# A change to a kernel

A Trainium2 kernel in raw Bass. Each change is traced through the code before it is run; then its result is given, and at the end why.

## The inputs

From the reference program:

~~~python
kernel_name = 'mk_gnn_resnorm_d4_gnn_r16_5b4d64'
~~~

The reference program's inputs, by name, type and shape:

~~~text
x: float32 [3125, 256]
src: int32 [100000]
dst: int32 [100000]
edge_attr_4: float32 [100000, 4]
edge_attr_8: float32 [100000, 8]
edge_weight: float32 [100000]
node_vec: float32 [3125]
L0_gnn_Wq: float32 [256, 256]
L0_gnn_bq: float32 [256]
L0_gnn_Wk: float32 [256, 256]
L0_gnn_bk: float32 [256]
L0_gnn_Wv: float32 [256, 256]
L0_gnn_bv: float32 [256]
L0_gnn_Wt: float32 [2, 8]
L0_gnn_bt: float32 [8]
L0_gnn_Wo: float32 [256, 256]
L0_gnn_bo: float32 [256]
L1_gnn_w1_s: float32 [64, 64]
L1_gnn_w1_v: float32 [64, 64]
L1_gnn_wsc_s: float32 [64, 64]
L1_gnn_wsc_v: float32 [64, 64]
L1_gnn_w2_s: float32 [128, 64]
L1_gnn_w2_v: float32 [128, 64]
L1_gnn_fc_w1: float32 [8, 64]
L1_gnn_fc_w2: float32 [64, 64]
L1_gnn_fc_w3: float32 [64, 256]
L1_gnn_g_s: float32 [64]
L1_gnn_g_v: float32 [64]
L2_gnn_Wq: float32 [256, 256]
L2_gnn_bq: float32 [256]
L2_gnn_Wk: float32 [256, 256]
L2_gnn_bk: float32 [256]
L2_gnn_Wv: float32 [256, 256]
L2_gnn_bv: float32 [256]
L2_gnn_Wo: float32 [256, 256]
L2_gnn_bo: float32 [256]
L3_gnn_W1: float32 [256, 256]
L3_gnn_b1: float32 [256]
L3_gnn_W2: float32 [256, 256]
L3_gnn_b2: float32 [256]
~~~

## The kernel

This version passes the check below. Parts that the changes do not touch are left out, as marked.

~~~python
from contextlib import ExitStack
import numpy as np
import concourse.bass as bass
from concourse import mybir
F32 = mybir.dt.float32
I32 = mybir.dt.int32
BF16 = mybir.dt.bfloat16
ALU = mybir.AluOpType
ACT = mybir.ActivationFunctionType
AX = mybir.AxisListType
P = 128
N_NODES = 3125
N_EDGES = 100000
D = 256
H = 8
DH = D // H
HC = DH + 1
AC = H * HC
MUL = 64
EC = 784
# ... lines 21 to 23 left out
NB = NT + 1
PAD_KEY = NB * P - 1
Q = 4
ME = Q * P
NM = (E_PAD + NB * (ME - 1)) // ME
U = 4
NM += -NM % U
NMA = NM + 6
NEG = -1.0e30
# ... lines 33 to 35 left out
    def __init__(self, i, off, before=0, per=U):
        self.i, self.off, self.before, self.per = i, off, before, per
        self.u, self.v = off % per, off % 2
    def done(self, lag=0):
        return self.i * self.per + (self.off + 1 + CREDIT - lag + self.before)
# ... lines 41 to 51 left out
    def wait(self, n=None):
        self.e.wait_ge(self.sem, self.i * self.per + (self.n if n is None else n))
# ... lines 54 to 63 left out
def gnn_kernel(nc, io, out):
    ctx = ExitStack()
    with ctx:
# ... lines 67 to 70 left out
        def dram(name, shape, dt=F32):
            return nc.dram_tensor(name, shape, dt, kind="Internal").ap()
        WD, WS = 3, 16
        TT = NMA * Q
        recs = {"d": dram("rec_d", [P * TT, WD]), "s": dram("rec_s", [P * TT, WS])}
# ... lines 76 to 82 left out
        ident = sb("ident", [P, P])
        ones = sb("ones", [P, P])
        x_sb = sb("x_sb", [P, NB, D])
        qz = sb("qz", [P, NB, D])
        acc_raw = sb("acc", [P, NB, AC + D])
        qp = acc_raw[:, :, AC:AC + D].bitcast(BF16)
        m_run = sb("m_run", [P, NB, H])
        jmap = {"d": sb("jmap_d", [1, NMA], I32), "s": sb("jmap_s", [1, NMA], I32)}
        deg = sb("deg", [P, NB])
        rec = {"d": sb("rec_sb_d", [P, U, Q, WD + 1]), "s": sb("rec_sb_s", [P, U, Q, WS])}
        all_d = sb("all_d", [P, TT, WD])
# ... lines 94 to 96 left out
        work = sb("work", [P, 2432])
        tri = work[:, 0:P]
        small = sb("small", [P, 640])
        wts = sb("wts", [P, 3 * 2 * D])
        rows = sb("rows", [P, 3 * D])
# ... lines 102 to 105 left out
        def S(name):
            if name not in sems:
                sems[name] = sem(name)
            return sems[name]
        T = nc.tensor
        V = nc.vector
        A = nc.scalar
        G = nc.gpsimd
        s_bar = sem("s_bar")
        the_vchain = Chain(None, S("c_vector"))
        def vchain(e):
            the_vchain.e = e
            return the_vchain
        bars = [0]
        programs = {k: [] for k in ("sync", "gpsimd", "scalar", "vector", "tensor")}
        def phase(**fns):
            bars[0] += 1
            meet = 5 * bars[0]
            for name, todo in programs.items():
                todo.append((fns.get(name), meet))
# ... lines 126 to 166 left out
        RH = 8
# ... lines 168 to 187 left out
        def consts_sync(e):
            s_in = S("s_in_d")
            e.dma_start(key_i, io["dst_key"]).then_inc(s_in, 16)
            e.dma_start(idxs["d"], io["src_idx"]).then_inc(s_in, 16)
            e.dma_start(ew, io["edge_weight"]).then_inc(s_in, 16)
# ... lines 193 to 215 left out
        phase(sync=consts_sync, vector=consts_vector, gpsimd=consts_gpsimd)
        def sort(k):
            key_in, idx_in = (io["dst_key"], io["src_idx"]) if k == "d" else (io["src_key"], io["dst_idx"])
# ... lines 219 to 221 left out
            s_mask, s_cnt, s_mac, s_pre, s_part, s_at, s_took = (S(f"s_sort_{n}") for n in (
                "mask", "cnt", "mac", "pre", "part", "at", "took"))
            one, each = (1, 0) if k == "d" else (2, NB)
            halves_ = [slice(h * HE, (h + 1) * HE) for h in range(2)]
# ... lines 226 to 231 stand in the diff
                c = vchain(e)
                e.wait_ge(s_in, 16 * n_in)
                c(V.tensor_scalar(tmp_i, key_i, 7, None, ALU.arith_shift_right))
# ... lines 235 to 241 left out
                if k == "s":
                    c(V.memset(by_src[:, :, EC:], 0.0))
# ... lines 244 to 248 left out
                c(V.tensor_scalar(tot_i, upto[:, EC - 1:EC], float(ME - 1), None, ALU.add))
# ... lines 250 to 254 left out
                e.sem_inc(s_mac, 1)
# ... lines 256 to 277 left out
                e.sem_inc(s_part, 1)
# ... lines 279 to 303 left out
            def totals(e):
# ... lines 305 to 323 left out
        def write_by_dst():
# ... lines 325 to 328 left out
            def fill_ring(e):
                e.wait_ge(S("s_pos_d"), 1)
                def turn(i, at_i):
                    for h in range(2):
                        if at_i is not None:
                            e.wait_ge(slot_of[h], at_i * (16 * RH) + 16 * RH)
                        at = i * (2 * RH) + h * RH
                        for w, col in parts:
# ... lines 337 to 339 left out
                            A.activation(o, col[:, bass.ds(at, RH)], ACT.Copy).then_inc(S("s_ring_d"), 1)
                        A.activation(pring[:, h * RH:(h + 1) * RH], pos_i[:, bass.ds(at, RH)], ACT.Copy)\
                            .then_inc(S("s_ring_d"), 1)
# ... lines 343 to 345 left out
            def scatter(e):
                per = len(parts) + 1
                e.wait_ge(S("s_fill"), 16 * 2 * FILLS)
                with e.Fori(0, EC // (2 * RH)) as i:
                    for h in range(2):
                        e.wait_ge(S("s_ring_d"), i * (2 * per) + (h + 1) * per)
                        e.sem_inc(S("s_gp"), 1)
# ... lines 353 to 357 left out
                for h in range(2):
                    e.wait_ge(slot_of[h], 16 * RH * (EC // (2 * RH)))
            return fill_ring, scatter
        def write_by_src():
# ... lines 362 to 373 left out
            def attrs(e, at, g):
                e.dma_start(rr[:, of(g), :], io["edge_attrs"][:, bass.ds(at, size[g]), :]).then_inc(came[g], 16)
# ... lines 376 to 396 left out
            def write(e, i, u):
                e.wait_ge(filled, i * U + u + 1)
                e.sem_inc(S("s_gp"), 1)
# ... lines 400 to 409 left out
        def first_projection():
            s_w, s_go, s_qz = sem("p0_w"), sem("p0_go"), sem("p0_qz")
# ... lines 412 to 417 left out
            def sync(e):
                for n, x in enumerate("qkv"):
                    e.dma_start(w[:, :, n * D:(n + 1) * D],
                                io[f"L0_gnn_W{x}"].rearrange("(c p) n -> p c n", p=P)).then_inc(s_w, 16)
                    e.dma_start(rows[:, n * D:(n + 1) * D],
                                io[f"L0_gnn_b{x}"].partition_broadcast(P)).then_inc(s_w, 16)
# ... lines 424 to 428 left out
            def tensor(e):
                e.wait_ge(s_go, 1)
# ... lines 431 to 451 left out
            def vector(e):
# ... lines 453 to 455 left out
                e.sem_inc(s_go, 1)
# ... lines 457 to 462 left out
                for j in range(NB):
# ... lines 464 to 468 left out
                    V.tensor_tensor(qz[:, j, :], ps[:, 2 + 2 * (j % 2), 0:D], rows[:, 0:D], ALU.add).then_inc(s_qz, 1)
                    V.tensor_tensor(kv[:, j % 2, :], ps[:, 3 + 2 * (j % 2), :], rows[:, D:3 * D], ALU.add)\
# ... lines 471 to 485 stand in the diff
        def stages(tag, *names, credit=CREDIT):
            made = {}
            for n in names:
                made[n] = sem(f"{tag}_{n}")
                credits.append((made[n], credit))
            return made
        def row_bcast(src):
            return src.partition_broadcast(P)
# ... lines 494 to 499 left out
        def project(tag, n_chunks, zin, loads, groups, evac, out_dma=None, prepare=None, prep_ws=None,
# ... lines 501 to 509 left out
            def load(e):
# ... lines 511 to 566 left out
            def vector(e):
# ... lines 568 to 574 left out
                e.sem_inc(s_ready, 1)
# ... lines 576 to 600 left out
        def rstd(e, c, s_act, n, stat, scale, tmp):
            c(V.tensor_scalar(tmp, stat, scale, LN_EPS, ALU.mult, ALU.add))
            c.wait()
            e.sem_inc(s_act[0], 1)
# ... lines 605 to 608 left out
        def layernorm(tag, before=None, after=None, roots=()):
# ... lines 610 to 613 left out
            todo = list(roots) + [tmp]
            base = roots_done[0]
            roots_done[0] += len(todo)
            def vector(e):
# ... lines 618 to 629 left out
                for j in range(NB):
                    c(V.tensor_scalar(x_sb[:, j, :], x_sb[:, j, :], mv[:, j, 0:1], mv[:, j, 1:2],
                                      ALU.subtract, ALU.mult))
# ... lines 633 to 635 left out
            def scalar(e):
                for n, t in enumerate(todo):
# ... lines 638 to 640 left out
        s_gather = [sem(f"gathered{u}") for u in range(2 * U)]
        rounds_gathered = [0] * (2 * U)
        def gathers(slots, macros):
            before = list(rounds_gathered)
            for m in range(macros):
                rounds_gathered[m % slots] += 16 * Q
            return before
        def macro_loops(ahead, first, body, after=None, start=0, side=None):
            def go(e):
                for m in range(ahead):
                    first(e, Macro(0, m))
                if side and side[0]:
                    side[0](e)
# ... lines 654 to 666 left out
        def attention(L, k, table):
            timed = L == 0
            only = ("ln", "mt", "dg", "mb", "td", "tx", "warm") if timed else ("s3", "st", "sp", "me")
            s = stages(f"a{L}", "rec", "oh", "tr", "oht", "qx", "prod", "mq", "f", "ef", "p", "pv", "sum", "flush", *only)
            if not timed:
                s_hm, s_hr = sem(f"a{L}_hm"), sem(f"a{L}_hr")
                credits.append((s_hr, 3))
            s_rec = [None] * U if timed else [sem(f"a{L}_rec{u}") for u in range(U)]
            s_go = sem(f"a{L}_go")
            cB = sem(f"a{L}_cB")
            AHEAD = 3
            START = 1
            side = write_by_src() if timed else {}
            gathered = gathers(U, NM + START + AHEAD)
            acc = acc_raw[:, :, 0:AC]
            r_sb = rec[k]
            oht = xs
            prod = big[:, 0:Q * D].rearrange("p (q c) -> p q c", q=Q)
            pvb = big[:, Q * D:Q * D + 2 * Q * AC].rearrange("p (u q c) -> p u q c", u=2, q=Q)
            col = lambda a, n: small[:, a:a + n]
# ... lines 687 to 691 left out
            mr = small[0:H, 200:201]
            warm = small[:, 280:281]
            dg = small[0:H, 208:216]
            r1 = col(224, 32)
            s3 = small[:, 288:336].bitcast(BF16)
            st3 = small[:, 336:400].bitcast(BF16)
            nh = [work[:, c:c + 256].bitcast(BF16) for c in (2048, 1024)]
            sel = small[:, 400:416].bitcast(BF16)
            bigI = work[:, 2304:2368].bitcast(BF16)
            identb = work[:, 2368:2432].bitcast(BF16)
            w0, w1, bt4 = rows[:, 0:8], rows[:, 8:16], rows[:, 16:48]
            bank7 = ps[:, 7, :]
            psQ = [ps[:, 1 + 2 * v * timed:3 + 2 * v * timed, :].rearrange("p b c -> p (b c)")
                   for v in range(2)]
            psO = [ps[:, 5 + v if timed else 3, 0:AC] for v in range(2)]
            times = bank7[:, 280:280 + 3 * Q].rearrange("p (q t) -> p q t", t=3)
            tp = rows[:, 64:64 + 3 * NB // 2].bitcast(BF16).rearrange("p (j t) -> p j t", t=3)
            tps = small[:, 256:268].rearrange("p (q t) -> p q t", t=3)
            turned = ps[:, 0, 0:Q * P // 2].bitcast(BF16)
            q_lag, o_lag = (2, 2) if timed else (1, 1)
            r = recs["s"].rearrange("(p m q) w -> m p (q w)", p=P, q=Q)
            def record(e, m):
                at = e.snap(m.index() * Q)
                e.wait_ge(s["mq"], m.done(U))
                A.activation(r_sb[:, m.u, :, 0:WD], all_d[:, bass.ds(at, Q), :], ACT.Copy)
                A.activation(r_sb[:, m.u, :, WD], all_d[:, bass.ds(at, Q), 1], ACT.Relu, scale=NEG)\
                    .then_inc(s["rec"], 1)
            def have_record(e, m):
                if timed:
# ... lines 721 to 723 left out
            def sync_a(e, m):
                at = e.snap(m.index())
                e.wait_ge(s["prod"], m.done(U))
                e.dma_start(r_sb[:, m.u, :, :].rearrange("p q w -> p (q w)"),
# ... lines 728 to 742 stand in the diff
            def pool_a(e, m):
                have_record(e, m)
                e.wait_ge(s["pv"], m.done(U))
                e.sem_inc(S("s_gp"), 1)
                for q in range(Q):
                    e.indirect_dma_start(
                        out=gat[:, m.u, q, :], out_offset=None, in_=table,
                        in_offset=bass.IndirectOffsetOnAxis(ap=r_sb[:, m.u, q, 0:1].bitcast(I32), axis=0),
                    ).then_inc(s_gather[m.u], 16)
            def pool(e):
                side_work = side.get("gpsimd")
                if timed:
                    macro_loops(AHEAD, pool_a, lambda e, M: pool_a(e, M(AHEAD)), start=START, side=side_work)(e)
                else:
                    def turn(e, M):
                        pool_a(e, M(AHEAD))
                        e.wait_ge(s_gather[M(0).u], M(0).turns(64) + gathered[M(0).u])
                        weight_values(e, M(0), G)
                    macro_loops(AHEAD, pool_a, turn, start=START)(e)
            def transposes(e, m):
                e.wait_ge(s["oh"], m.done())
                e.wait_ge(s["oht"], m.done(1))
                for q in range(Q):
                    last = T.transpose(turned[:, q * P:(q + 1) * P], top(oh[:, m.u, q, :]), identb)
                last.then_inc(s["tr"], 1)
            def queries(e, m, some=range(Q), j=None):
# ... lines 769 to 772 left out
                for q in some:
                    to = psQ[m.v][:, q * D:(q + 1) * D]
                    if timed:
                        last = T.matmul(to, oht[:, m.v, q * P:(q + 1) * P], qz[:, bass.ds(j, 1), :],
# ... lines 777 to 779 left out
                    T.matmul(to, o, qp[:, bass.ds(j, 1), 0:D], start=True, stop=False)
# ... lines 781 to 793 left out
            def maxima(e, m, z=None, ahead=None):
                if timed:
                    e.wait_ge(s["mq"], m.done())
                    T.transpose(bank7[0:H, 16:16 + P], mq, ident[:, :]).then_inc(s["mt"], 1)
# ... lines 798 to 800 left out
                    T.matmul(bank7[:, 144:144 + H], ones[0:H, :], dg, start=True, stop=True).then_inc(s["mb"], 1)
                else:
                    j = bucket(e, ahead)
                    e.wait_ge(s["s3"], m.done())
                    T.transpose(bank7[0:96, 192:256].bitcast(BF16), s3, identb).then_inc(s["st"], 1)
                    e.wait_ge(s["sp"], m.done())
                    for h in range(H):
                        e.wait_ge(s_hr, m.i * (U * H) + (m.off * H + h + 1))
# ... lines 809 to 812 left out
                    for q in range(Q):
                        last = T.matmul(bank7[:, 152 + q * H:160 + q * H], oht[:, m.v, q * P:(q + 1) * P], mn,
                                        start=True, stop=True)
                    last.then_inc(s["me"], 1)
            def sums(e, m, some=range(Q)):
# ... lines 818 to 823 left out
                if some[-1] == Q - 1:
                    last.then_inc(s["sum"], 1)
            def node_scores(h, b, v):
                for q in range(Q):
                    c = q * H + h
                    T.matmul(ps[:, b, q * P:(q + 1) * P], sel[0:96, c:c + 1].to_broadcast([96, P]),
# ... lines 830 to 836 stand in the diff
                queries(e, Macro(0, 0))
                transposes(e, Macro(0, 1))
                if timed:
                    node_times(e, Macro(0, 1))
                if timed:
# ... lines 842 to 849 left out
                def turn(e, M):
                    if timed:
# ... lines 852 to 862 left out
            def evac(e, m):
                e.wait_ge(s["tr"], m.done())
                e.wait_ge(s["qx"] if timed else s["me"], m.done(2))
                if not timed:
# ... lines 867 to 874 left out
            def act(e, m):
                if not timed:
# ... lines 877 to 879 left out
                e.wait_ge(s["sum"], m.done(2))
                A.activation(pvb[:, m.v, :, :].rearrange("p q (h c) -> p q h c", c=HC)[:, :, :, DH],
# ... lines 882 to 891 stand in the diff
                    log_times(e, Macro(0, 0))
                    preload(e, Macro(0, 0))
# ... lines 894 to 900 left out
                def turn(e, M):
                    if timed:
# ... lines 903 to 911 left out
            def one_hot(e, m, q):
                if q == 0:
                    have_record(e, m)
                    e.wait_ge(s["sum"], m.done(U))
# ... lines 916 to 943 left out
            def score_timed(c, e, a, z, nxt, b, y):
# ... lines 945 to 973 left out
                V.tensor_scalar(dg, ident[0:H, 0:H], mr, None, ALU.mult).then_inc(s["dg"], 1)
# ... lines 975 to 988 left out
            def score_plain(c, e, a, _z, nxt, _b, y):
# ... lines 990 to 1005 left out
                V.tensor_tensor(s3[:, 64:96], r1, s3[:, 32:64], ALU.subtract).then_inc(s["s3"], 1)
# ... lines 1007 to 1009 left out
                for h in range(H):
                    e.wait_ge(s_hm, a.i * (U * H) + (a.off * H + h + 1))
# ... lines 1012 to 1014 left out
                e.wait_ge(s_hr, a.i * (U * H) + (a.off * H + H + 3))
# ... lines 1016 to 1024 left out
            def multiply(e, m):
                e.wait_ge(s_gather[m.u], m.turns(64) + gathered[m.u])
                V.tensor_tensor(prod, psQ[m.v].rearrange("p (q c) -> p q c", q=Q), gat[:, m.u, :, 0:D],
                                ALU.mult).then_inc(s["prod"], 1)
            def weight_values(e, m, engine=V):
                e.wait_ge(s["p"], m.done())
                pw = pvb[:, m.v, :, :].rearrange("p q (h c) -> p q h c", c=HC)
                gv = gat[:, m.u, :, D:2 * D].rearrange("p q (h c) -> p q h c", c=DH)
                engine.tensor_tensor(pw[:, :, :, 0:DH], gv, pw[:, :, :, DH:HC].to_broadcast([P, Q, H, DH]),
                                ALU.mult).then_inc(s["pv"], 1)
            def rescale(c, e, m, j):
                aj = acc[:, bass.ds(j, 1), :].rearrange("p a (h c) -> p (a h) c", c=HC)
                e.wait_ge(s["ef"], m.done())
                e.wait_ge(s["flush"], m.done(1))
                return c(V.tensor_tensor(aj, aj, bcast(ff[m.v], 2, [P, H, HC]), ALU.mult))
            def add_sums(c, e, m, j, k_fl):
                aj = acc[:, bass.ds(j, 1), :].rearrange("p a (h c) -> p (a h) c", c=HC)
                c.wait(k_fl)
                e.wait_ge(s["sum"], m.done())
# ... lines 1044 to 1077 stand in the diff
                    for q in range(Q):
                        one_hot(e, Macro(0, m), q)
                if timed:
                    for _ in times_1(cc, e, Macro(0, 0)):
# ... lines 1082 to 1095 left out
            phase(sync=sync, gpsimd=pool, scalar=scalar, tensor=tensor, vector=dve)
        cc_per = {0: 16, 2: 7}
        def attention_by_node(table):
            s = stages("a2", "far", "oh", "tr", "oht", "qx", "prod", "s3", "st", "sp", "mq", "me", "f", "ef", "p",
                       "pv", "sum", "rs", "flush")
            s_hm, s_hr = sem("a2_hm"), sem("a2_hr")
            credits.append((s_hr, 3))
            s_rec = [sem(f"a2_rec{u}") for u in range(U)]
            gathered = gathers(U, U + 1 + NM)
            s_go = sem("a2_go")
            cB = sem("a2_cB")
            PAIRS = H // 2
            acc = acc_raw[:, :, 0:AC]
            r_sb = rec["s"]
            oht = [work[:, u * 512:(u + 1) * 512] for u in range(U)]
            nh = [wts[:, u * 256:(u + 1) * 256].bitcast(BF16) for u in range(U)]
            st3 = [wts[:, 1024 + v * 256:1280 + v * 256].bitcast(BF16) for v in range(2)]
            prod = big[:, 0:Q * D].rearrange("p (q c) -> p q c", q=Q)
            pvb = big[:, Q * D:Q * D + 2 * Q * AC].rearrange("p (u q c) -> p u q c", u=2, q=Q)
            away = big[:, 3136:3648].rearrange("p (q n) -> p q n", q=Q)
            col = lambda a, n: small[:, a:a + n]
# ... lines 1117 to 1121 left out
            sel = col(456, 4).bitcast(BF16)
            sel_f = col(464, 8)
            bigI = work[:, 2304:2368].bitcast(BF16)
            identb = work[:, 2368:2432].bitcast(BF16)
# ... lines 1126 to 1138 left out
            def gather(e, m):
                e.wait_ge(s_rec[m.u], m.turns(16))
                e.wait_ge(s["pv"], m.done(U))
                e.sem_inc(S("s_gp"), 1)
                for q in range(Q):
# ... lines 1144 to 1146 left out
                    ).then_inc(s_gather[m.u], 16)
            def weight_values(e, m):
                e.wait_ge(s_gather[m.u], m.turns(64) + gathered[m.u])
                e.wait_ge(s["p"], m.done())
                pw = pvb[:, m.v, :, :].rearrange("p q (h c) -> p q h c", c=HC)
                gv = gat[:, m.u, :, D:2 * D].rearrange("p q (h c) -> p q h c", c=DH)
                G.tensor_tensor(pw[:, :, :, 0:DH], gv, pw[:, :, :, DH:HC].to_broadcast([P, Q, H, DH]),
                                ALU.mult).then_inc(s["pv"], 1)
            def pool_turn(e, M):
                weight_values(e, M(0))
                gather(e, M(U))
            def pool(e):
                G.memset(acc, 0.0).then_inc(S("zeroed"), 1)
                macro_loops(U, gather, pool_turn, start=1)(e)
            def bucket(e, m):
                return e.value_load(jmap["s"][0:1, bass.ds(m.index(), 1)], min_val=0, max_val=NB - 1)
            def turn_one_hots(e, m):
                e.wait_ge(s["oh"], m.done())
                e.wait_ge(s["oht"], m.done(1))
                e.wait_ge(s["sp"], m.done(2))
                for q in range(Q):
                    last = T.transpose(turned[:, q * P:(q + 1) * P], top(oh[:, m.u, q, :]), identb)
                last.then_inc(s["tr"], 1)
            def queries(e, m):
# ... lines 1171 to 1173 left out
                for q in range(Q):
                    o = top(oht[m.u][:, q * P:(q + 1) * P])
                    to = psQ[:, q * D:(q + 1) * D]
                    T.matmul(to, o, qp[:, bass.ds(j, 1), 0:D], start=True, stop=False)
                    T.matmul(to, o, qp[:, bass.ds(j, 1), D:2 * D], start=False, stop=False)
                    last = T.matmul(to, o, top(qz[:, bass.ds(j, 1), :]), start=False, stop=True)
# ... lines 1180 to 1206 left out
            def sums(e, m, some):
# ... lines 1208 to 1212 left out
                if some[-1] == Q - 1:
                    last.then_inc(s["sum"], 1)
# ... lines 1215 to 1226 left out
            def tensor(e):
                m = [Macro(0, n) for n in range(3)]
                e.wait_ge(s_go, 1)
# ... lines 1230 to 1236 left out
                node_scores(e, m[0], 1)
                queries(e, m[2])
                tensor_turn(e, lambda lag: Macro(0, lag), start=True)
# ... lines 1240 to 1250 stand in the diff
                A.activation(nh[m.u], turned, ACT.Identity, scale=-1.0, bias=1.0)
                A.activation(oht[m.u], turned, ACT.Copy).then_inc(s["oht"], 1)
            def keep_scores(e, m):
                e.wait_ge(s["st"], m.done())
                A.activation(st3[m.v][0:24, :], scores, ACT.Copy).then_inc(s["sp"], 1)
            def exponents(e, m):
                e.wait_ge(s["f"], m.done())
                e.wait_ge(s["sum"], m.done(2))
                A.activation(pvb[:, m.v, :, :].rearrange("p q (h c) -> p q h c", c=HC)[:, :, :, DH],
# ... lines 1260 to 1266 left out
            def scalar(e):
                m = [Macro(0, n) for n in range(3)]
                e.wait_ge(s_go, 1)
# ... lines 1270 to 1277 left out
            def multiply(e, m):
                e.wait_ge(s_gather[m.u], m.turns(64) + gathered[m.u])
# ... lines 1280 to 1286 left out
            def split_scores(c, e, m, k):
# ... lines 1288 to 1291 left out
                V.tensor_tensor(t[:, :, 2, :], t[:, :, 1, :], top(t[:, :, 1, :]), ALU.subtract).then_inc(s["s3"], 1)
# ... lines 1293 to 1299 left out
            def add_sums(e, m, j):
                e.wait_ge(s["rs"], m.done())
                e.wait_ge(s["sum"], m.done())
# ... lines 1303 to 1332 left out
            def vector(e):
# ... lines 1334 to 1342 left out
                e.sem_inc(s_go, 1)
# ... lines 1344 to 1400 left out
        def softmax_over_edges():
# ... lines 1402 to 1405 left out
            part = small[:, 8:16]
            rz = small[:, 16:24]
            def vector(e):
# ... lines 1409 to 1411 left out
                V.tensor_tensor(Fv, m_run[:, 0:NT, :], bcast(gmax, 1, [P, NT, H]), ALU.subtract).then_inc(S("n0_f"), 1)
# ... lines 1413 to 1415 left out
                V.tensor_reduce(part, den.rearrange("p j h -> p h j"), AX.X, ALU.add).then_inc(S("n0_f"), 1)
# ... lines 1417 to 1426 left out
            def tensor(e):
                e.wait_ge(S("n0_f"), 2)
                T.matmul(ps[:, 7, 0:H], ones[:, :], part, start=True, stop=True).then_inc(S("n0_z"), 1)
# ... lines 1430 to 1434 left out
        phase(vector=v_ln, scalar=a_ln)
        INV_SQRT3 = 3.0 ** -0.5
        y_scale = MUL ** -0.5
        def layer1():
# ... lines 1439 to 1443 left out
            for c in range(2):
                for which, (ws, wv) in enumerate((("L1_gnn_w1_s", "L1_gnn_w1_v"), ("L1_gnn_wsc_s", "L1_gnn_wsc_v"))):
                    for half in range(2):
                        w = ws if c == 0 and half == 0 else wv
                        loads.append((w_blocks(c, which)[half * MUL:(half + 1) * MUL, half * MUL:(half + 1) * MUL],
                                      io[w]))
            groups = [(c, 0, 2 * P, [(c, wy[:, c, :])]) for c in range(2)]
            def split(e, c):
                c(V.tensor_copy(qz[:, :, 0:MUL], x_sb[:, :, 0:MUL]))
                for d in range(3):
                    c(V.tensor_copy(qz[:, :, (d + 1) * MUL:(d + 2) * MUL], x_sb[:, :, MUL + d::3]))
                c.wait()
            def evac(e, m, pp, st):
                V.tensor_scalar(qz[:, bass.ds(m.index(), 1), :].rearrange("p a (c n) -> p (a c) n", c=2),
# ... lines 1458 to 1460 left out
            def clear(e):
                V.memset(wts[:, 0:4 * P], 0.0).then_inc(w_zero, 1)
                e.wait_ge(w_zero, 1)
            phase(vector=clear)
            project("p1", 2, qz, loads, groups, evac, store_rows(y1, D), prepare=split)
            s = stages("e1", "oh", "tr", "at", "h1", "g1", "h2", "g2", "w", "wac", "wr", "msg", "sum", "flush")
            s_rec = [sem(f"e1_rec{u}") for u in range(U)]
            gathered = gathers(U, NM + 3)
            cB = sem("e1_cB")
            r_sb = rec["s"]
            fc1 = [rows[0:Q * WS, t * P:(t + 1) * P] for t in range(2)]
            fc2 = rows[:, 256:384]
            fc3 = rows[:, 384:640]
            at = work[0:Q * WS, 0:P]
            h1 = work[:, 128:384]
            h2 = work[:, 384:640]
            wac = work[:, 1536:2048].rearrange("p (q a n) -> p q a n", q=Q, a=2)
            wb = work[:, 2048:2304].rearrange("p (q n) -> p q n", q=Q)
# ... lines 1479 to 1486 left out
            acc = acc_raw[:, :, 0:2 * D]
            def sync_a(e, m):
                i = e.snap(m.index())
                e.wait_ge(s["msg"], m.done(U))
                r = recs["s"].rearrange("(p m q) w -> m p (q w)", p=P, q=Q)
                e.dma_start(r_sb[:, m.u, :, :].rearrange("p q w -> p (q w)"),
                            r[bass.ds(i, 1)].rearrange("a p c -> p (a c)")).then_inc(s_rec[m.u], 16)
            def sync(e):
                e.wait_ge(S("e1_go"), 1)
                for q in range(Q):
                    half, t = q // 2 * MUL, q % 2
                    e.dma_start(fc1[t][WS * q + 6:WS * q + 14, half:half + MUL], io["L1_gnn_fc_w1"]).then_inc(S("e1_fc"), 16)
                for half in (0, MUL):
                    e.dma_start(fc2[half:half + MUL, half:half + MUL], io["L1_gnn_fc_w2"]).then_inc(S("e1_fc"), 16)
                    e.dma_start(fc3[half:half + MUL, :], io["L1_gnn_fc_w3"]).then_inc(S("e1_fc"), 16)
                macro_loops(3, sync_a, lambda e, M: sync_a(e, M(3)))(e)
            def pool_a(e, m):
                e.wait_ge(s_rec[m.u], m.turns(16))
                e.wait_ge(s["msg"], m.done(U))
                e.sem_inc(S("s_gp"), 1)
                for q in range(Q):
# ... lines 1508 to 1510 left out
                    ).then_inc(s_gather[m.u], 16)
            def transposes(e, m):
                e.wait_ge(s_rec[m.u], m.turns(16))
                e.wait_ge(s["g2"], m.done(1))
                e.sem_inc(S("s_pe"), 1)
                T.transpose(ps[0:Q * WS, 0, 0:P], r_sb[:, m.u, :, :].rearrange("p q w -> p (q w)"), ident[:, :])                    .then_inc(s["tr"], 1)
# ... lines 1517 to 1522 left out
            def layer_2(e, m):
                e.wait_ge(s["g1"], m.done())
                e.wait_ge(s["g2"], m.done(1))
                e.sem_inc(S("s_pe"), 1)
# ... lines 1527 to 1537 left out
            def sums(e, m, q):
# ... lines 1539 to 1546 left out
                if q == Q - 1:
                    ins.then_inc(s["sum"], 1)
# ... lines 1549 to 1579 left out
            def one_hot(e, m, q):
                if q == 0:
                    e.wait_ge(s_rec[m.u], m.turns(16))
                    e.wait_ge(s["sum"], m.done(U))
# ... lines 1584 to 1586 left out
            def messages(c, e, m, nxt):
# ... lines 1588 to 1592 left out
                e.wait_ge(s_gather[m.u], m.turns(64) + gathered[m.u])
# ... lines 1594 to 1602 left out
                e.wait_ge(s["sum"], m.done(2))
# ... lines 1604 to 1613 left out
            def add_sums(c, e, m):
                j = e.value_load(jmap["s"][0:1, bass.ds(m.index(), 1)], min_val=0, max_val=NB - 1)
                e.wait_ge(s["flush"], m.done(1))
                e.wait_ge(s["sum"], m.done())
# ... lines 1618 to 1620 left out
            def dve(e):
                c = vchain(e)
                c(V.memset(deg[:, :], 0.0))
                c(V.memset(rows[:, 0:384], 0.0))
                c.wait()
                e.sem_inc(S("e1_go"), 1)
# ... lines 1627 to 1638 left out
                    assert c.n - c.at == per
                    add_sums(c, e, M(0))
                macro_loops(0, None, turn)(e)
            def pool(e):
                G.memset(acc, 0.0).then_inc(S("zeroed"), 1)
                macro_loops(3, pool_a, lambda e, M: pool_a(e, M(3)))(e)
            phase(sync=sync, gpsimd=pool,
                  scalar=macro_loops(2, act, lambda e, M: act(e, M(2))), tensor=tensor, vector=dve)
            w2 = wts[:, 0:P].rearrange("p (k n) -> p k n", k=2)
            s_act = (sem("o1_go"), sem("o1_root"))
            dn = small[:, 0:NB]
            def by_degree(at, to):
                return G.tensor_tensor(to.rearrange("p (a n) -> p a n", a=1), acc[:, at, :],
                                       bcast(dn[:, at], 2, [P, 1, 2 * D]), ALU.mult)
            def scale(e):
                c = vchain(e)
                c(V.tensor_scalar(deg[:, :], deg[:, :], 1.0, None, ALU.max))
                c.wait()
                e.sem_inc(s_act[0], 1)
                e.wait_ge(s_act[1], 1)
                c(V.reciprocal(dn, deg[:, :]))
                c.wait()
            def root(e):
                e.wait_ge(s_act[0], 1)
                A.activation(deg[:, :], deg[:, :], ACT.Sqrt).then_inc(s_act[1], 1)
            phase(vector=scale, scalar=root)
# ... lines 1665 to 1675 left out
            def rms(e, c, s_act, n_root):
# ... lines 1677 to 1695 left out
                for d in range(3):
                    xd = x_sb[:, :, MUL + d::3]
                    c(V.tensor_tensor(xd, xd, qz[:, :, (d + 1) * MUL:(d + 2) * MUL], ALU.add))
                c.wait()
            v1_, a1_ = layernorm("l1", before=rms, roots=[small[:, 192:192 + 2 * NB]])
            phase(vector=v1_, scalar=a1_)
        layer1()
        def softmax_by_node(e, c):
            den = acc4[:, :, :, DH]
# ... lines 1705 to 1708 left out
        def layer2():
            qkv("p2", 2, kv2)
            attention_by_node(kv2)
            out_proj("o2", 2, prepare=softmax_by_node)
            v, a = layernorm("l2")
            phase(vector=v, scalar=a)
        def layer3():
            s = stages("e3", "rec", "oh", "sum", "flush")
            gathered = gathers(U, NM + 3)
            r_sb = rec["d"]
            acc = acc_raw[:, :, 0:D]
            def record(e, m):
                at = e.snap(m.index() * Q)
                e.wait_ge(s["sum"], m.done(U))
                A.activation(r_sb[:, m.u, :, 0:WD], all_d[:, bass.ds(at, Q), :], ACT.Copy).then_inc(s["rec"], 1)
# ... lines 1724 to 1726 left out
            def pool_a(e, m):
                e.wait_ge(s["rec"], m.done())
                e.wait_ge(s["sum"], m.done(U))
                e.sem_inc(S("s_gp"), 1)
                for q in range(Q):
                    e.indirect_dma_start(
                        out=gat[:, m.u, q, 0:D], out_offset=None, in_=x3,
                        in_offset=bass.IndirectOffsetOnAxis(ap=r_sb[:, m.u, q, 0:1].bitcast(I32), axis=0),
                    ).then_inc(s_gather[m.u], 16)
            def pool(e):
                e.wait_ge(S("e3_x"), 16)
                macro_loops(3, pool_a, lambda e, M: pool_a(e, M(3)))(e)
            def pe(e, m):
                e.wait_ge(s["oh"], m.done())
                e.wait_ge(s_gather[m.u], m.turns(64) + gathered[m.u])
                e.wait_ge(s["flush"], m.done(2))
                for q in range(Q):
                    last = T.matmul(ps[:, 5 + m.v, 0:D], oh[:, m.u, q, :], gat[:, m.u, q, 0:D],
                                    start=(q == 0), stop=(q == Q - 1))
                last.then_inc(s["sum"], 1)
            def tensor(e):
                macro_loops(0, None, lambda e, M: pe(e, M(0)))(e)
            def dve_a(e, m):
                e.wait_ge(s["rec"], m.done())
                e.wait_ge(s["sum"], m.done(U))
# ... lines 1752 to 1755 left out
            def dve_b(e, m):
                j = e.value_load(jmap["d"][0:1, bass.ds(m.index(), 1)], min_val=0, max_val=NB - 1)
                e.wait_ge(s["flush"], m.done(1))
                e.wait_ge(s["sum"], m.done())
                aj = acc[:, bass.ds(j, 1), :]
                V.tensor_tensor(aj, aj, ps[:, 5 + m.v, 0:D], ALU.add).then_inc(s["flush"], 1)
            def dve(e):
                V.memset(acc, 0.0).then_inc(S("e3_z"), 1)
# ... lines 1764 to 1784 left out
            def normalize(e, c, s_act, n):
# ... lines 1786 to 1793 left out
                e.sem_inc(s_act[0], 1)
# ... lines 1795 to 1803 left out
            v, a = layernorm("l3", before=normalize, roots=[small[:, 128:128 + NB]])
            phase(vector=v, scalar=a)
# ... lines 1806 to 1810 left out
            phase(sync=store)
# ... lines 1812 to 1814 left out
        def run(e, todo):
            for fn, meet in todo:
                if fn:
# ... lines 1818 to 1831 stand in the diff
        @block.vector
        def _(e):
            run(e, programs["vector"])
        @block.tensor
        def _(e):
            run(e, programs["tensor"])
def layout(inputs):
    def pad(a, fill):
# ... lines 1840 to 1842 left out
        return out.reshape((P, EC) + a.shape[1:])
    src, dst = inputs["src"], inputs["dst"]
    more = EC // (NM // U)
    ins = {
        "x": inputs["x"],
        "dst_key": pad(dst, PAD_KEY), "src_idx": pad(src, 0),
        "src_key": pad(src, PAD_KEY), "dst_idx": pad(dst, 0),
# ... lines 1850 to 1860 left out
def kernel(**inputs):
# ... lines 1862 to 1865 left out
    io = {name[3:]: nc.dram_tensor(name, a.shape, mybir.dt.from_np(a.dtype), kind="ExternalInput").ap()
# ... lines 1867 to 1870 left out
~~~

## The check

Each version is built for the chip and then run in the instruction-level simulator with its race detector on. The run must end, and the outputs must be finite and agree with the reference within bounds. A version can fail by a data race, a semaphore race, a deadlock, NaN or inf, wrong values, a read of memory that it has not written, or a refusal by the build. The simulator fills memory that was never written with NaN and refuses most reads of bytes that still belong to an earlier tile.

## Change 1, to the kernel above

~~~diff
--- before.py
+++ after.py
@@ -226,6 +226,7 @@
             psC = ps[0:NB, 0:2, 0:HE]
             psP = [ps[:, 4 + 2 * v:6 + 2 * v, 0:HE] for v in range(2)]
             def load(e):
+                e.wait_ge(S("s_pos_d"), 1)
                 e.dma_start(key_i, key_in).then_inc(s_in, 16)
                 e.dma_start(idx_i, idx_in).then_inc(s_in, 16)
             def place(e):
@@ -471,15 +472,49 @@
                         .then_inc(s_kv, 1)
                 e.wait_ge(s_qz, NB)
             return dict(sync=sync, tensor=tensor, vector=vector)
-        _, place, totals = sort("d")
-        phase(vector=place, tensor=totals)
+        _, place_d, totals_d = sort("d")
         fill_ring, scatter = write_by_dst()
         load, place, totals = sort("s")
         project0 = first_projection()
+        def early_loads(e):
+            wt = io["L0_gnn_Wt"]
+            e.dma_start(rows[:, 0:8], row_bcast(wt[0])).then_inc(S("s_wt"), 16)
+            e.dma_start(rows[:, 8:16], row_bcast(wt[1])).then_inc(S("s_wt"), 16)
+            for q in range(Q):
+                e.dma_start(rows[:, 16 + q * H:16 + (q + 1) * H], row_bcast(io["L0_gnn_bt"])).then_inc(S("s_wt"), 16)
+            e.dma_start(deg[:, :], io["node_vec"]).then_inc(S("s_wt"), 16)
+        def sorted_records(e):
+            records = recs["d"].rearrange("(p t) w -> p t w", p=P)
+            for h in range(2):
+                e.wait_ge(S(f"s_put_d{h}"), 16 * RH * (EC // (2 * RH)))
+            e.dma_start(all_d[:, 0:FIRST, :], records[:, 0:FIRST, :]).then_inc(S("s_first_d"), 16)
+            e.dma_start(all_d[:, FIRST:, :], records[:, FIRST:, :]).then_inc(S("s_rest_d"), 16)
+        def prepare_first(e):
+            c = vchain(e)
+            tp = rows[:, 64:64 + 3 * NB // 2].bitcast(BF16).rearrange("p (j t) -> p j t", t=3)
+            left = small[:, 0:NB]
+            e.wait_ge(S("s_wt"), 16 * 7)
+            c(V.tensor_copy(tp[:, :, 0], deg[:, :]))
+            c.wait()
+            c(V.tensor_tensor(left, deg[:, :], tp[:, :, 0], ALU.subtract))
+            c.wait()
+            c(V.tensor_copy(tp[:, :, 1], left))
+            c.wait()
+            c(V.tensor_tensor(tp[:, :, 2], left, tp[:, :, 1], ALU.subtract))
+            c(V.memset(m_run[:, :, :], NEG))
+            c(V.tensor_copy(work[:, 2368:2432].bitcast(BF16), ident[:, :]))
+            c(V.memset(wts[:, :], 0.0))
+            e.wait_ge(S("s_ring_d"), (len(("source", "node", "time")) + 1) * (EC // RH))
+            c(V.memset(acc_raw[:, :, 0:AC], 0.0))
+            c.wait()
+        def row_bcast(src):
+            return src.partition_broadcast(P)
+        FIRST = 8 * Q
         def both(*fns):
             return lambda e: [fn(e) for fn in fns]
-        phase(sync=both(load, project0["sync"]), vector=both(place, project0["vector"]),
-              tensor=both(totals, project0["tensor"]), scalar=fill_ring, gpsimd=scatter)
+        phase(sync=both(load, project0["sync"], early_loads, sorted_records),
+              vector=both(place_d, place, project0["vector"], prepare_first),
+              tensor=both(totals_d, totals, project0["tensor"]), scalar=fill_ring, gpsimd=scatter)
         xs = work[:, 0:1024].rearrange("p (u c) -> p u c", u=2)
         xt = work[:, 1024:2048].rearrange("p (u c) -> p u c", u=2)
         stage = big[:, 0:1024].rearrange("p (u c) -> p u c", u=2)
@@ -728,15 +763,6 @@
                             r[bass.ds(at, 1)].rearrange("a p c -> p (a c)")).then_inc(s_rec[m.u], 16)
             def sync(e):
                 if timed:
-                    wt = io["L0_gnn_Wt"]
-                    e.dma_start(w0, row_bcast(wt[0])).then_inc(S("s_wt"), 16)
-                    e.dma_start(w1, row_bcast(wt[1])).then_inc(S("s_wt"), 16)
-                    for q in range(Q):
-                        e.dma_start(bt4[:, q * H:(q + 1) * H], row_bcast(io["L0_gnn_bt"])).then_inc(S("s_wt"), 16)
-                    e.dma_start(deg[:, :], io["node_vec"]).then_inc(S("s_wt"), 16)
-                    e.dma_start(all_d[:, :, :].rearrange("p t w -> p (t w)"),
-                                recs["d"].rearrange("(p t) w -> p (t w)", p=P)).then_inc(S("s_wt"), 16)
-                    e.wait_ge(s_go, 1)
                     macro_loops(0, None, lambda e, M: None, side=side["sync"])(e)
                 else:
                     macro_loops(AHEAD, sync_a, lambda e, M: sync_a(e, M(AHEAD)), start=START)(e)
@@ -830,7 +856,6 @@
                              st3[0:96, :], start=(q == 0), stop=False)
                 T.matmul(ps[:, b, :], bigI, nh[v], start=False, stop=True).then_inc(s_hm, 1)
             def tensor(e):
-                e.wait_ge(s_go, 1)
                 transposes(e, Macro(0, 0))
                 if timed:
                     node_times(e, Macro(0, 0))
@@ -882,10 +907,11 @@
                              v4(sm), ACT.Exp).then_inc(s["p"], 1)
                 A.activation(ff[m.v], dd, ACT.Exp).then_inc(s["ef"], 1)
             def scalar(e):
-                e.wait_ge(s_go, 1)
                 if timed:
+                    e.wait_ge(S("s_first_d"), 16)
                     for m in range(U):
                         record(e, Macro(0, m))
+                    e.wait_ge(S("s_rest_d"), 16)
                 evac(e, Macro(0, 0))
                 evac(e, Macro(0, 1))
                 if timed:
@@ -1044,34 +1070,6 @@
                 V.tensor_tensor(aj, aj, psO[m.v].rearrange("p (h c) -> p h c", c=HC), ALU.add).then_inc(s["flush"], 1)
             def dve(e):
                 c = vchain(e)
-                c(V.memset(acc, 0.0))
-                c(V.memset(m_run[:, :, :], NEG))
-                c(V.tensor_copy(identb, ident[:, :]))
-                if not timed:
-                    c(V.tensor_scalar(qz[:, :, :], qz[:, :, :], DH ** -0.5, None, ALU.mult))
-                for part in range(0 if timed else 2):
-                    c.wait()
-                    c(V.tensor_copy(qp[:, :, part * D:(part + 1) * D], qz[:, :, :]))
-                    c.wait()
-                    c(V.tensor_tensor(qz[:, :, :], qz[:, :, :], qp[:, :, part * D:(part + 1) * D], ALU.subtract))
-                if timed:
-                    e.sem_inc(S("c_nv"), 1)
-                    c(V.memset(wts[:, :], 0.0))
-                    e.wait_ge(S("s_wt"), 16 * 8)
-                    left = small[:, 0:NB]
-                    c(V.tensor_copy(tp[:, :, 0], deg[:, :]))
-                    c.wait()
-                    c(V.tensor_tensor(left, deg[:, :], tp[:, :, 0], ALU.subtract))
-                    c.wait()
-                    c(V.tensor_copy(tp[:, :, 1], left))
-                    c.wait()
-                    c(V.tensor_tensor(tp[:, :, 2], left, tp[:, :, 1], ALU.subtract))
-                else:
-                    c(V.tensor_scalar(bigI, ident[:, :], NEG, None, ALU.mult))
-                    for b in range(3):
-                        c(V.tensor_copy(sel[32 * b:32 * b + 32, :], ident[32 * b:32 * b + 32, 32 * b:32 * b + 32]))
-                c.wait()
-                e.sem_inc(s_go, 1)
                 score = score_timed if timed else score_plain
                 cc = Chain(e, cB)
                 for m in range(AHEAD - 1):
@@ -1240,11 +1238,11 @@
                 macro_loops(0, None, lambda e, M: tensor_turn(e, lambda lag: M(1 + lag)))(e)
             def one_hots(e, m):
                 e.wait_ge(s_rec[m.u], m.turns(16))
-                e.wait_ge(s["sum"], m.done(U))
                 for q in range(Q):
                     last = A.activation(away[:, q, :], iota[:, :], ACT.Abs, scale=-1.0, bias=r_sb[:, m.u, q, 1:2])
                 last.then_inc(s["far"], 1)
                 e.wait_ge(s["far"], m.done())
+                e.wait_ge(s["sum"], m.done(U))
                 A.activation(oh[:, m.u, :, :], away, ACT.Relu, scale=-1.0, bias=1.0).then_inc(s["oh"], 1)
             def keep_one_hots(e, m):
                 e.wait_ge(s["tr"], m.done())
@@ -1818,14 +1816,20 @@
                     fn(e)
                 e.drain().then_inc(s_bar, 1)
                 e.wait_ge(s_bar, meet)
+        def run_awaited(e, todo):
+            for fn, meet in todo:
+                if fn:
+                    fn(e)
+                e.sem_inc(s_bar, 1)
+                e.wait_ge(s_bar, meet)
         @block.sync
         def _(e):
             for counter, start in credits:
                 e.sem_inc(counter, start)
-            run(e, programs["sync"])
+            run_awaited(e, programs["sync"])
         @block.gpsimd
         def _(e):
-            run(e, programs["gpsimd"])
+            run_awaited(e, programs["gpsimd"])
         @block.scalar
         def _(e):
             run(e, programs["scalar"])
~~~

### Trace

1. Hunks in order.
 - `load` gains a wait on `s_pos_d`; it writes `key_i` and `idx_i` and increments `s_in`.
 - The phase that ran `place` and `totals` for "d" is merged into the next one. `early_loads` (`rows`, `deg`, `s_wt`), `sorted_records` (`all_d`, `s_first_d`, `s_rest_d`) and `prepare_first` (`rows`, `small`, `m_run`, `work`, `wts`, `acc_raw`) are added.
 - `sync` of attention loses its loads and its `s_go` wait.
 - `tensor` and `scalar` lose `s_go`; `scalar` gains `s_first_d` and `s_rest_d`.
 - `dve` loses its whole preparation, with `c_nv` and `s_go`.
 - `one_hots` of layer 2 waits on `sum` later.
 - `run_awaited` puts a plain `sem_inc(s_bar, 1)` in place of the drain on sync and gpsimd.

2. Constants. EC = 784 and RH = 8. E_PAD = 100352 if it is P * EC. 3125 nodes in blocks of 128 give 25 blocks, so NB = 26. NM = (100352 + 26*511)//512 = 221, rounded to 224; NMA = 230 and TT = 920. FIRST = 32 columns, which is 8 macros.

3. Can the load for "s" overwrite `key_i` while `place_d` reads it? Sync waits for `s_pos_d` >= 1, the semaphore that already releases `fill_ring` to read `pos_i`, so it announces finished positions. Its increment is in omitted lines. Does `fill_ring` read `key_i`? In the earlier arrangement the load ran beside `fill_ring` with no wait at all, so that overlap is not new. Of sync's work `place_d` itself needs only what `consts_sync` issued one phase before (`s_in_d`, `s_fill`), and `totals_d` waits only on vector, so no cycle with sync forms: sync waits on vector, and from sync vector waits only on DMAs already issued.

4. Do the two sorts confuse their shared semaphores? `s_sort_*` names are common to both, but `one, each = (1, 0) if k == "d" else (2, NB)` makes the second sort's thresholds continue from the first's. Vector runs `place_d` before `place`, and tensor runs `totals_d` before `totals`, in the order of those thresholds. The exact hand-offs of masks and `psC` are in omitted lines; the printed offsets are consistent with removing the barrier.

5. The wait on the ring. A turn of `fill_ring` has two halves; each half increments `s_ring_d` once per part and once for `pring`. `scatter` waits `i * (2 * per) + (h + 1) * per` with per = 4. First trip: 4 and 8. Middle trip i = 24: 196 and 200. Last trip i = 48: 388 and 392. `prepare_first` waits 4 * 98 = 392, exactly the total. Could this deadlock? Scalar needs `s_pos_d` and slots from gpsimd, gpsimd needs only the ring and `s_fill`; vector raised `s_pos_d` in `place_d`, and `consts_sync` issued the fills one phase before. No edge returns to `prepare_first`. The memset of `acc_raw` therefore follows every activation that reads the columns.

6. `sorted_records`. Each half's 49 trips scatter RH = 8 DMAs, 16 apiece: 16*8*49 = 6272, the same figure `scatter` waits for on `slot_of[h]`. Is `s_put_d{h}` the same semaphore as `slot_of[h]`? That binding is in omitted lines, so the name cannot be confirmed here. If it is, the full total is awaited, and the Trainium skill's DMA page says the full increment means the data has landed. The fills of `recs` precede through `s_fill`, which gpsimd awaits before the first scatter.

7. Reading `all_d`. First DMA: columns 0..31. `scalar` waits `s_first_d` >= 16, then records macros 0..3, columns 0..15. The other 888 columns wait on `s_rest_d` before `evac`. Each semaphore carries one DMA, so no increment of another can meet the wait. Layer 3's reads come phases after scalar's wait. Shapes agree: [P, 32, 3] and [P, 888, 3].

8. `early_loads` over `rows`. The projection's vector code reads `rows[:, 0:D]` while forming `qz`; does a DMA to `rows[:, 0:48]` arrive too soon? It stands behind `project0["sync"]`, whose tail is omitted. That function stores the k/v results, for which vector increments `s_kv`, and the `qz` addition of block j precedes the k/v addition of block j on the strict FIFO vector queue. A wait for the last `s_kv` would cover the last bias read; that wait is not printed. `s_wt` counts 1 + 1 + 4 + 1 = 7, and the vector waits 16 * 7. Only after that are `deg` and the tp split used.

9. `prepare_first` itself. `tp` is `rows[:, 64:103]`, disjoint from the DMA's 0:48. The read-after-write chain on `tp[..., 0]`, `left` and `tp[..., 1]` has `c.wait()` between links. Then `wts` is zeroed: is the projection still reading it? Vector evacuated every block's PSUM and ends with `e.wait_ge(s_qz, NB)`, so the matmuls are done. Whether a ring buffer lies in `small[:, 0:26]` or `work[:, 2368:2432]`, which scatter might still be reading, depends on omitted views. The closing `c.wait()` plus vector's drained barrier publishes `m_run`, identb, `wts` and `acc` to attention.

10. The removed block. Its untimed branch prepared `qp`, `bigI` and `sel` in `attention`. `layer2` now calls `attention_by_node(kv2)`, which has its own preparation and its own `s_go`, so that branch has no printed user. The timed branch, together with the loads removed from `sync`, maps item by item to `prepare_first`, `early_loads` and, for `all_d`, `sorted_records`. `s_go` loses its increment together with its waits in `sync`, `tensor` and `scalar`; no other printed attention wait names it. `c_nv` loses its increment too; no printed line waits on it.

11. Names. `early_loads` uses `row_bcast` defined below it, but phase functions run when the programs are emitted, after both definitions. `FIRST` likewise. `place_d` and `totals_d` keep the first sort's closures beside `place` and `totals`, which hold the second's.

12. `one_hots`. The wait on `sum` protects `oh[:, m.u]`, written only by the Relu, and the wait now stands immediately before the Relu. `away` is a single buffer, written by Abs on scalar after the preceding Relu; between them `keep_one_hots` waits on `tr`, which tensor raises only after waiting for that Relu's `oh`. The `far` wait still separates Abs from Relu. r_sb is still guarded by `s_rec`.

13. `run_awaited`. The Trainium skill's PSUM page warns that an increment on a sequencer-only instruction is not a completion signal, so a trailing GpSimd computation could escape the barrier. Printed GpSimd computations carry their own increments: `weight_values` gives `pv`, and `G.memset(acc)` gives `zeroed`. `scatter` ends by waiting on both slots, and layer 3 awaits `e3_x`. Sync issues only DMAs, each with its own semaphore. `consts_gpsimd` and the issue of `by_degree` are omitted, so whether their results are awaited inside the phase is not visible. The count still holds: five increments per phase against `meet = 5 * bars`.

14. Weighing. The printed counts (392, 6272, 112, the two single-DMA semaphores and the barrier) all close, and no printed line leaves a reader without its writer. The riskiest new access is the memset of `acc_raw` beside the scalar fill, closed by the wait for 392. What remains is a race through unseen constants on gpsimd or unseen views in `small` and `work`. The forecast is a pass, with a data race as the leading alternative.

Verdict before the run: it passes the check (chance of passing: 71 in 100).

### Result

The version failed with a data race.

~~~text
RaceCondition: Single-core race (core 0)
WRITE(rec_sb_s) without proper synchronization with prior op READ(rec_sb_s) that updates gathered1 to 7248, but this WRITE only waited on gathered1 >= 7232. The current op is SDMA packets on HWDGE queue of SP (qSPDynamicHW) engines 0,1,2,3,4,5,6,7,8,9,10,11,12,13,14,15 (#592 on engine 0).
Prior Instruction I-982 :  PL DMACopy out=[dt.float32@gat_set+2048:[[8192, 128], [1, 256]]] in=[dt.float32@y1_set:[[256, 3328], [1, 256]], dt.int32@rec_sb_s_set+64:[[256, 128], [1, 1]], R[Pool_last_index_980]] queue=qPoolDynamic mode=Copy oob_is_err=True cce_op=AluOpType.bypass single_packet=False ant_dge_precooked=False  update:S[gathered1]+=16
Current Instruction I-426 :  SP DMACopy wait:S[a2_prod]>=2 out=[dt.float32@rec_sb_s_set+64:[[256, 128], [1, 64]]] in=[dt.float32@rec_s_set+64:[[14720, 128], [1, 64]]] queue=qSPDynamicHW mode=Copy oob_is_err=True cce_op=AluOpType.bypass single_packet=False ant_dge_precooked=True  update:S[a2_rec1]+=16
~~~

## Trying a fix

The prior op is layer 1's Pool gather for slot 1, q = 0, which reads indices from `rec_sb_s`; the current op is layer 2's SP load of that slot. Attention issues 224 + 1 + 3 = 228 macros, leaving `gathered1` at 57 * 64 = 3648. Layer 1 issues 227 but `messages` likely consumes only macros 0 to 224: its last wait on slot 1 is 3648 + 56 * 64 = 7232. Run-ahead macro 225 starts with the increment to 7248, and nobody awaits it. The drain used to stand before Pool's barrier increment; `run_awaited` on gpsimd replaces it with a bare `sem_inc`. A repair must await every issued gather, run-ahead included, before that increment. Pool itself knows the totals, so it should wait there, in all four gather loops, which leaves `run_awaited` in place.

~~~diff
--- before.py
+++ after.py
@@ -681,4 +681,7 @@
                 rounds_gathered[m % slots] += 16 * Q
             return before
+        def await_gathers(e, before, macros):
+            for u in range(U):
+                e.wait_ge(s_gather[u], before[u] + 16 * Q * len(range(u, macros, U)))
         def macro_loops(ahead, first, body, after=None, start=0, side=None):
             def go(e):
@@ -786,4 +789,5 @@
                         weight_values(e, M(0), G)
                     macro_loops(AHEAD, pool_a, turn, start=START)(e)
+                await_gathers(e, gathered, NM + START + AHEAD)
             def transposes(e, m):
                 e.wait_ge(s["oh"], m.done())
@@ -1157,4 +1161,5 @@
                 G.memset(acc, 0.0).then_inc(S("zeroed"), 1)
                 macro_loops(U, gather, pool_turn, start=1)(e)
+                await_gathers(e, gathered, U + 1 + NM)
             def bucket(e, m):
                 return e.value_load(jmap["s"][0:1, bass.ds(m.index(), 1)], min_val=0, max_val=NB - 1)
@@ -1641,4 +1646,5 @@
                 G.memset(acc, 0.0).then_inc(S("zeroed"), 1)
                 macro_loops(3, pool_a, lambda e, M: pool_a(e, M(3)))(e)
+                await_gathers(e, gathered, NM + 3)
             phase(sync=sync, gpsimd=pool,
                   scalar=macro_loops(2, act, lambda e, M: act(e, M(2))), tensor=tensor, vector=dve)
@@ -1735,4 +1741,5 @@
                 e.wait_ge(S("e3_x"), 16)
                 macro_loops(3, pool_a, lambda e, M: pool_a(e, M(3)))(e)
+                await_gathers(e, gathered, NM + 3)
             def pe(e, m):
                 e.wait_ge(s["oh"], m.done())
~~~

Layer 1's Pool now waits for `gathered1` >= 3648 + 57 * 64 = 7296 before its barrier increment, so layer 2's load follows all four index reads. The totals repeat the arguments of `gathers`, whose sums already serve as the next layer's bases; a wrong count would deadlock. Later increments are issued by Pool after the wait. The main risk is another access in layer 2, layer 3 or the final store that relied on the removed drains and was hidden by this stop. Chance of passing: 80 in 100.

The patched version passed the check.

The run confirms that waiting for layer 1's run-ahead gathers removes the race; no chip ran the patched version. That `messages` consumes only macros 0 to 224 rested on left-out lines, and 7232 bears out that it stops short of macro 225. The waits after the other three gather loops were not tested alone. "a wrong count would deadlock" holds only for one too large; one too small leaves gathers unawaited. Those gathers no longer overlap the barrier. "A repair must await every issued gather, run-ahead included, before that increment" is too strict: for this race, layer 2's `sync` could wait instead, before its loads.

## Why change 1 failed

A write on another DMA queue must be ordered after the earlier read, here by a wait that covers the reader's increment: the detector's message shows the waiting stop at 7232, short of 7248, and the Trainium skill's DMA page makes the full completion count the ordering. Before the change, Pool's drain stood between the leftover gathers and the next phase; that it covered them is inferred from that kernel's pass. Chip harm is unclear and not run: the ordering is missing, but several phases lie between the two operations.

The trace in hindsight. Step 13 went wrong. It wrote "Printed GpSimd computations carry their own increments" and "Sync issues only DMAs, each with its own semaphore", treating an increment as though someone waited on it. The second is also false as worded, since `early_loads` puts seven DMAs on `s_wt`. The step also overlooked that Pool's main work is indirect DMAs. Its "layer 3 awaits `e3_x`" is no completion wait for Pool's gathers either: `pool` there waits on `e3_x` before its gathers, not after them.

The printed code was enough to raise the suspicion: `pool_a(e, M(3))` runs three macros ahead, and the printed waits on `s_gather` belong to consumers, with none after Pool's loop. How far the loops run is in omitted lines.

Step 13's "The count still holds" checks only how many barrier increments arrive, not what they certify. Step 14 then named "the memset of `acc_raw`" as the riskiest access and placed the remaining race risk in unseen constants or views, whereas the suspect gathers stood in printed lines, although layer 2's record load is in omitted ones. The arithmetic of steps 2, 5 and 6 (NM = 224, 392, 6272) recounts correctly.

To carry over. When a drain before a barrier becomes a plain increment, list each DMA and each compute instruction that the engine issued in the phase, and find what orders its completion before the next conflicting access to its bytes, whether a wait in that phase or a later one. Prefetches beyond the last consumed trip can have an increment but no waiter.
